# A change to a kernel

A Trainium2 kernel in raw Bass. Each change is traced through the code before it is run; then its result is given, and at the end why.

## The inputs

From the reference program:

~~~python
kernel_name = 'mk_cond_seq_d1_seqx_r4_af4df1'
~~~

The reference program's inputs, by name, type and shape:

~~~text
x: float32 [16, 256, 256]
cond_1024: float32 [16, 256]
L0_cond_ln_g: float32 [256]
L0_cond_ln_b: float32 [256]
L0_cond_Wg: float32 [256, 256]
L0_cond_bg: float32 [256]
L0_cond_Wb: float32 [256, 256]
L0_cond_bb: float32 [256]
L0_cond_Wqkv: float32 [768, 256]
L0_cond_bqkv: float32 [768]
L0_cond_Wp: float32 [256, 256]
L0_cond_bp: float32 [256]
L0_cond_W1: float32 [1024, 256]
L0_cond_b1: float32 [1024]
L0_cond_W2: float32 [256, 1024]
L0_cond_b2: float32 [256]
~~~

## The kernel

This version passes the check below. Parts that the changes do not touch are left out, as marked.

~~~python
from contextlib import ExitStack
import concourse.bass as bass
from concourse import mybir
F32 = mybir.dt.float32
F32R = mybir.dt.float32r
F16 = mybir.dt.float16
BF16 = mybir.dt.bfloat16
ALU = mybir.AluOpType
ACT = mybir.ActivationFunctionType
AX = mybir.AxisListType
P = 128
B, N, D, H = 16, 256, 256, 16
HD = D // H
KT = D // P
TT = N // P
HH = H // 2
EPS = 1e-5
MAX_ROW = P - 2
PART_ROW = (0, 4, 1, 5)
VC = 2 * HD
LAG = 3
PR = 8
# ... lines 23 to 29 stand in the diff
S_OT1, S_OT0 = 5, 13
def cond_block(nc, x, condT, vectors, WgT, WbT, WqkvT, WpT, bp, out):
    with ExitStack() as ctx:
        def sb(name, shape, dt=F32):
            return ctx.enter_context(nc.sbuf_tensor(name, shape, dt))
        def pb(name):
            return ctx.enter_context(nc.psum_tensor(name, [P, 512], F32))
        def sem(name):
            return ctx.enter_context(nc.semaphore(name))
        wqkv = sb("wqkv", [P, KT, 3 * D])
        wqkv_h = sb("wqkv_h", [P, KT, 3 * D], F32R)
        wqkv_l = sb("wqkv_l", [P, KT, 3 * D], F32R)
        wp = sb("wp", [P, KT, D])
        wp_h = sb("wp_h", [P, KT, D], F32R)
        wp_l = sb("wp_l", [P, KT, D], F32R)
        wg = sb("wg", [P, KT, D])
        wb = sb("wb", [P, KT, D])
        cond = sb("cond", [P, KT, B])
        vrows = sb("vrows", [7 * KT, P])
        vecs = sb("vecs", [P, 7, KT])
        row = sb("row", [1, D])
        bias_cols = sb("bias_cols", [P, KT, P])
        bias_b = sb("bias_b", [P, D])
# ... lines 53 to 60 stand in the diff
        gb_hl = sb("gb_hl", [P, 2 * D], F32R)
        pick = sb("pick", [P, B])
        pick_b = sb("pick_b", [P, P], F32R)
        xa = sb("xa", [P, NX, TT, D])
        stats = sb("stats", [P, TT, 6])
        mv = sb("mv", [P, TT, 2])
        pause = sb("pause", [P, 1])
        vare = sb("vare", [P, 2, TT])
# ... lines 69 to 76 stand in the diff
        qk_h = sb("qk_h", [P, 2, 2, 2, N], F32R)
        qk_l = sb("qk_l", [P, 2, 2, 2, N], F32R)
        qst = sb("qst", [P, 2, H, N], F32R)
        kst = sb("kst", [P, 2, H, N], F32R)
        v_st = sb("v_st", [P, 2, TT, H, VC])
# ... lines 82 to 94 left out
        h1b = sb("h1b", [P, TT, D])
        y = sb("y", [P, 2, TT, D])
        st_ps = [pb("st0"), pb("st1")]
# ... lines 98 to 126 stand in the diff
        gbl_ready = sem("gbl_ready")
        gb_zero = sem("gb_zero")
# ... lines 129 to 132 left out
        bias_done = sem("bias_done")
        bias_ready = sem("bias_ready")
        consts_ready = sem("consts_ready")
        v_step = sem("v_step")
        rstd_ready = sem("rstd_ready")
        xn_ready = sem("xn_ready")
        xdb_ready = sem("xdb_ready")
# ... lines 140 to 147 stand in the diff
        kh_ready = sem("kh_ready")
        ql_ready = sem("ql_ready")
        kl_ready = sem("kl_ready")
# ... lines 151 to 172 left out
        def wait(eng, s, value):
            if value > 0:
                eng.wait_ge(s, value)
        def raw(ap):
            return ap.bitcast(F32)
        def has(a):
            return 0 <= a < B
        def first(a):
            return a == 0
        def half(a):
            return a // 2
        def par(a):
# ... lines 185 to 191 stand in the diff
        out_t = out.rearrange("b (p t) d -> b p t d", p=P)
# ... lines 193 to 229 stand in the diff
                    sp.wait_ge(gbl_ready, 1)
                    sp.wait_ge(gb_zero, 1)
                    sp.dma_start(raw(gb_hl[B:2 * B, :]), raw(gb_l[:])).then_inc(gbl_in, 16)
# ... lines 233 to 238 stand in the diff
        @block.gpsimd
        def _(pool):
            pool.memset(ident[:], 0.0).then_inc(ident_zero, 1)
# ... lines 242 to 244 left out
            def maxima(a, g):
# ... lines 246 to 249 left out
                for r, m in ((0, m_h), (1, m_l)):
                    pool.dma_start(raw(qst[MAX_ROW + r:MAX_ROW + 1 + r, p, g * HH:(g + 1) * HH, :])
                                 .rearrange("a h (t n) -> a (h t) n", t=TT),
                                 raw(m[:, g, :])).then_inc(max_in[g][p], 16)
            def norm_x(a):
                wait(pool, rstd_ready, 1 * a + 1)
                wait(pool, xnT_done, 1 * a)
# ... lines 257 to 272 left out
            def step(b):
                for h in range(H):
                    if h == 4:
                        one, two = has(b + 3), has(b - 2)
                        if one:
                            wait(pool, v_step, 3 * (b + 3) + 3)
                            wait(pool, xn_ready, 1 * (b + 3))
                        if two:
                            wait(pool, ln2_step, 4 * (b - 2) + 3)
                            wait(pool, y_ready, 1 * (b - 2))
                        which = slice(0 if one else 1, 2 if two else 1)
                        pool.tensor_tensor(rstd[:, which], vare[:, which], minus_half[:, which],
                                           ALU.pow).then_inc(rstd_ready, 1)
                    if h == 2 and has(b - 2):
                        wait(pool, gb_done, 1 * (b - 3) + 1)
                        pool.tensor_copy(pick_b[:], pick[:, b - 2:b - 1].broadcast_to([P, P])).then_inc(pick_b_ready, 1)
                    if h == 3:
                        maxima(b, 1)
                    if h == 10:
                        maxima(b + 1, 0)
                    if h == 6 and has(b - 2):
                        wait(pool, gb_ready, 1 * (b - 2) + 1)
                        wait(pool, h1_ready, 1 * (b - 2) + 1)
                        wait(pool, y_ready, 1 * (b - 3) + 1)
# ... lines 297 to 315 stand in the diff
        def _(act):
            def high_h(a):
                if not has(a):
                    return
                wait(act, hT_ready, 1 * a + 1)
                wait(act, v_done, 1 * (a - 2) + 1)
                nc.scalar.activation(hT_h[:, par(a)], hT[:], ACT.Copy).then_inc(hTh_ready, 1)
            def high_max(a, g, ps):
                wait(act, mT_done, 2 * a + g + 1)
                wait(act, max_in[g][1 - par(a)], 32 * half(a - 1) + 32)
                nc.scalar.activation(m_h[:, g, :], ps[0:HH * TT, 0:P], ACT.Copy, scale=-1.0).then_inc(mh_ready, 1)
            def high_q(a):
                if not has(a):
                    return
                wait(act, q_done, 1 * a + 1)
                wait(act, stack_in[1][par(a)], 16 * NSTK * half(a))
                wait(act, stack_in[0][par(a)], 16 * NSTK * half(a))
                for g in range(KT):
                    o = nc.scalar.activation(qk_h[:, par(a), 0, g, :], m0[:, g * N:(g + 1) * N],
                                             ACT.Identity, bias=vecs[:, 4, g:g + 1])
                o.then_inc(qh_ready, 1)
            def high_k(a):
                if not has(a):
                    return
                wait(act, k_done, 1 * a + 1)
                for g in range(KT):
                    o = nc.scalar.activation(qk_h[:, par(a), 1, g, :], m1[:, g * N:(g + 1) * N],
                                             ACT.Identity, bias=vecs[:, 5, g:g + 1])
                o.then_inc(kh_ready, 1)
# ... lines 345 to 350 left out
            def step(b):
                for h in range(H):
# ... lines 353 to 368 left out
                    if h == S_AT + 1 and has(b - 1):
                        wait(act, attT_done, 1 * (b - 1) + 1)
                        wait(act, proj_done, 1 * (b - 2) + 1)
                        nc.scalar.activation(aT_h[:].rearrange("p k n -> p (k n)"), pv_ps[1][:],
                                             ACT.Copy).then_inc(aTh_ready, 1)
                    if h == S_VH and has(b + 1):
# ... lines 375 to 377 left out
                        nc.scalar.activation(v_st[:, par(a), :, :, 0:HD],
                                             m0[:].rearrange("p (t h d) -> p t h d", t=TT, h=H),
                                             ACT.Copy).then_inc(v_ready, 1)
# ... lines 381 to 396 stand in the diff
                        wait(act, st_done, i + 1)
# ... lines 398 to 413 stand in the diff
            def maximum(a, h):
                if not has(a):
                    return
                wait(dve, sa_done, 16 * a + h + 1)
                wait(dve, mT_done, 2 * (a - 2) + h // HH + 1)
# ... lines 419 to 423 left out
            def low_max(a, g):
                if not has(a):
                    return
                wait(dve, mh_ready, 2 * a + g + 1)
                dve.scalar_tensor_tensor(out=m_l[:, g, :], in0=(m1, pv_ps[0])[g][0:HH * TT, 0:P], scalar=-1.0,
                                         in1=m_h[:, g, :], op0=ALU.mult, op1=ALU.subtract).then_inc(ml_ready, 1)
            def normalise(a, g, stage):
# ... lines 431 to 436 left out
                if stage == 1:
                    wait(dve, rec_ready, 2 * a + g + 1)
                    wait(dve, attT_done, 1 * (a - 1) + 1)
                    dve.tensor_tensor(att[:, :, g * P:(g + 1) * P].rearrange("p t (h d) -> p t h d", h=HH),
                                      sums[:, :, :, 0:HD], rec[:, g].broadcast_to([P, TT, HH, HD]),
                                      ALU.mult).then_inc(att_ready, 1)
            def low_qk(a, t, ps, hi_ready, lo_ready):
                if not has(a):
                    return
                wait(dve, hi_ready, 1 * a + 1)
                if t == 0:
                    wait(dve, stack_in[1][par(a)], 16 * NSTK * half(a))
                    wait(dve, stack_in[0][par(a)], 16 * NSTK * half(a))
                for g in range(KT):
                    o = dve.scalar_tensor_tensor(out=qk_l[:, par(a), t, g, :], in0=ps[:, g * N:(g + 1) * N],
                                                 scalar=vecs[:, 4 + t, g:g + 1], in1=qk_h[:, par(a), t, g, :],
                                                 op0=ALU.add, op1=ALU.subtract)
                o.then_inc(lo_ready, 1)
            def norm1(a, stage):
# ... lines 456 to 462 stand in the diff
                if stage == 1:
                    wait(dve, v_step, 3 * a + 1)
                    dve.memset(pause[:], 0.0)
                    for t in range(TT):
                        o = dve.bn_aggr(mv[:, t, :], stats[:, t, :])
                    o.then_inc(v_step, 1)
                if stage == 2:
                    wait(dve, v_step, 3 * a + 2)
                    dve.tensor_scalar(vare[:, 0], mv[:, :, 1], EPS, None, ALU.add).then_inc(v_step, 1)
                if stage == 3:
                    wait(dve, rstd_ready, 1 * a + 1)
                    wait(dve, xnT_done, 1 * a)
                    for t in range(TT):
# ... lines 476 to 485 stand in the diff
                wait(dve, aTh_ready, 1 * a + 1)
                dve.tensor_tensor(aT_l[:].rearrange("p k n -> p (k n)"), pv_ps[1][:],
                                  aT_h[:].rearrange("p k n -> p (k n)"), ALU.subtract).then_inc(aTl_ready, 1)
            def residual(a, stage):
                if not has(a):
                    return
                if stage == 0:
# ... lines 493 to 495 left out
                    dve.tensor_tensor(h1[:].rearrange("p t n -> p (t n)"), m1[:],
                                      xbuf(a).rearrange("p t n -> p (t n)"), ALU.add).then_inc(h1_ready, 1)
# ... lines 498 to 508 left out
                if stage == 3:
                    wait(dve, ln2_step, 4 * a + 2)
                    dve.tensor_scalar(vare[:, 1], mv2[:, :, 1], EPS, None, ALU.add).then_inc(ln2_step, 1)
                if stage == 4:
                    wait(dve, y_out[par(a)], 16 * half(a))
# ... lines 514 to 518 left out
                if stage == 5:
                    wait(dve, ln2_step, 4 * a + 4)
                    wait(dve, rstd_ready, 1 * a + 6)
                    wait(dve, h1b_ready, 1 * a + 1)
                    for t in range(TT):
                        o = dve.scalar_tensor_tensor(out=y[:, par(a), t, :], in0=y[:, par(a), t, :],
                                                     scalar=rstd[:, 1, t:t + 1], in1=h1b[:, t, :],
# ... lines 526 to 544 stand in the diff
                    (1, 0): [lambda: residual(b - 2, 1)],
                    (2, 0): [lambda: residual(b - 2, 2)],
                    (2, 1): [lambda: low_max(b, 1)],
                    (3, 0): [lambda: residual(b - 2, 3), lambda: norm1(b + 3, 0)],
                    (3, 1): [lambda: norm1(b + 3, 1)],
                    (4, 1): [lambda: norm1(b + 3, 2)],
                    (5, 1): [lambda: low_qk(b + 2, 0, m0, qh_ready, ql_ready)],
                    (6, 0): [lambda: normalise(b - 1, 1, 0)],
                    (6, 1): [lambda: low_qk(b + 2, 1, m1, kh_ready, kl_ready)],
# ... lines 554 to 569 stand in the diff
                    maximum(b + 1, h)
                    for part in between.get((h, 1), []):
                        part()
            dve.memset(ones[:], 1.0).then_inc(consts_ready, 1)
            dve.memset(minus_half[:], -0.5).then_inc(consts_ready, 1)
# ... lines 575 to 602 stand in the diff
            def mm(o, l, r, start, stop):
                return nc.tensor.matmul(o, l, r, start=start, stop=stop)
            def parts(o, l_h, l_l, r_h, r_l, k):
                for n, (l, r) in enumerate(((l_h, r_h), (l_l, r_h), (l_h, r_l))):
                    last = mm(o, l, r, k == 0 and n == 0, k == KT - 1 and n == 2)
                return last
            def project_qk(a, t, ps, done, quarter):
                p, g, k = par(a), quarter // KT, quarter % KT
                c = t * D + g * P
                o = parts(ps[:, g * N:(g + 1) * N], wqkv_h[:, k, c:c + P], wqkv_l[:, k, c:c + P],
                          hT_h[:, p, k, :], hT_l[:, p, k, :], k)
                if quarter == 3:
                    o.then_inc(done, 1)
# ... lines 616 to 622 left out
            def project_out(quarter):
                t, k = quarter // KT, quarter % KT
                o = parts(m1[:, t * D:(t + 1) * D], aT_h[:, k, t * P:(t + 1) * P],
                          aT_l[:, k, t * P:(t + 1) * P], wp_h[:, k, :], wp_l[:, k, :], k)
                if quarter == 3:
                    o.then_inc(proj_done, 1)
            def scores_max(a, h):
# ... lines 630 to 637 stand in the diff
                for t in range(TT):
                    o = mm(sa_ps[h % 2][:, t * N:(t + 1) * N], qst[0:MAX_ROW, p, h, t * P:(t + 1) * P],
                           kst[0:MAX_ROW, p, h, :], True, True)
# ... lines 641 to 648 stand in the diff
                for t in range(TT):
                    o = mm(st_ps[h % 2][:, t * N:(t + 1) * N], kst[:, p, h, t * P:(t + 1) * P],
                           qst[:, p, h, :], True, True)
                o.then_inc(st_done, 1)
            def weigh(b, q):
                p, g, c = par(b), q // 2, q % 2 * N
                wait(pe, exp_done, 16 * b + 4 * q + 4)
# ... lines 656 to 662 stand in the diff
                    wait(pe, ml_ready, 2 * b + 2)
# ... lines 664 to 669 stand in the diff
                        o = mm(pv_ps[g][32 * j:32 * j + VC, c:c + N], v_st[:, p, k, h, :],
                               p32[:, h % PR, k * N:(k + 1) * N], k == 0, k == TT - 1)
# ... lines 672 to 681 left out
            def warm_up(n):
                for _ in range(n):
                    mm(sa_ps[1][:], zeros[:, 0:P], zeros[:], True, True)
            def transpose_max(a, g, ps):
                if not has(a):
# ... lines 687 to 704 stand in the diff
                        scores(b, h)
                    scores_max(b + 1, h)
                    a, j = (b, h - LAG) if h >= LAG else (b - 1, h - LAG + H)
# ... lines 708 to 710 left out
                        out_by_token(b - 1, 1)
                    if h == S_OT0:
# ... lines 713 to 718 stand in the diff
                            pe.wait_ge(gbl_in, 16)
                        wait(pe, pick_b_ready, 1 * (b - 2) + 1)
                        wait(pe, ml_ready, 2 * min(b, B - 1) + 2)
                        wait(pe, att_ready, 2 * min(b - 1, B - 1) + 1)
                        mm(pv_ps[0][:], pick_b[:], gb_hl[:], True, True).then_inc(gb_done, 1)
                    for quarter in [n for n in range(4) if Q_SLOTS[n] == h and has(b + 2) and not first(b + 1)]:
                        if quarter == 0:
                            wait(pe, hTl_ready, 1 * (b + 2) + 1)
                        project_qk(b + 2, 0, m0, q_done, quarter)
                    for quarter in [n for n in range(4) if K_SLOTS[n] == h and has(b + 2) and not first(b + 1)]:
                        if quarter == 0:
                            wait(pe, h1_ready, 1 * (b - 2) + 1)
                            wait(pe, kl_ready, 1 * (b + 1) + 1)
                        project_qk(b + 2, 1, m1, k_done, quarter)
                    if h == S_MT0 and has(b + 1):
                        wait(pe, h1_ready, 1 * (b - 2) + 1)
                        wait(pe, kl_ready, (1 * (b + 2) + 1) if has(b + 2) else B)
                        transpose_max(b + 1, 0, m1)
                    for quarter in [n for n in range(4) if V_SLOTS[n] == h and has(b + 1)]:
                        if quarter == 0:
                            wait(pe, ql_ready, (1 * (b + 2) + 1) if has(b + 2) else B)
# ... lines 740 to 748 left out
                    for quarter in [n for n in range(4) if P_SLOTS[n] == h and has(b - 1)]:
                        if quarter == 0 and first(b - 1):
                            pe.wait_ge(wpl_ready, 1)
                        if quarter == 0:
                            wait(pe, aTl_ready, 1 * (b - 1) + 1)
                            wait(pe, h1_ready, 1 * (b - 2) + 1)
                            wait(pe, kl_ready, (1 * (b + 2) + 1) if has(b + 2) else B)
# ... lines 756 to 779 stand in the diff
                for m in range(KT):
                    for k in range(KT):
# ... lines 782 to 792 stand in the diff
    import numpy as np
    from concourse.bass_utils import run_bass_kernel_spmd
# ... lines 795 to 818 left out
~~~

## The check

Each version is built for the chip and then run in the instruction-level simulator with its race detector on. The run must end, and the outputs must be finite and agree with the reference within bounds. A version can fail by a data race, a semaphore race, a deadlock, NaN or inf, wrong values, a read of memory that it has not written, or a refusal by the build. The simulator fills memory that was never written with NaN and refuses most reads of bytes that still belong to an earlier tile.

## Change 1, to the kernel above

~~~diff
--- before.py
+++ after.py
@@ -23,7 +23,8 @@
 Q_SLOTS, K_SLOTS, V_SLOTS, P_SLOTS = (0, 1, 3, 4), (1, 3, 4, 5), (7, 7, 8, 9), (11, 12, 13, 15)
 S_MT1, S_GB, S_AT, S_MT0, S_XT = 1, 3, 8, 8, 11
 S_QH, S_KH, S_VH = 5, 6, 10
-WARM = 14
+WARM = (9, 5)
+PIECE = 2
 NSTK = 8
 NX = 6
 S_O1, S_O0 = 3, 11
@@ -53,8 +54,7 @@
         ones = sb("ones", [P, N])
         ident = sb("ident", [P, P])
         zeros = sb("zeros", [P, 512], BF16)
-        gT = sb("gT", [P, KT, B])
-        bT = sb("bT", [P, KT, B])
+        gb_part = sb("gb_part", [P, KT, B])
         gfull = sb("gfull", [P, KT, B])
         bfull = sb("bfull", [P, KT, B])
         gb_l = sb("gb_l", [B, 2 * D], F32R)
@@ -69,8 +69,6 @@
         rstd = sb("rstd", [P, 2, TT])
         minus_half = sb("minus_half", [P, 2, TT])
         xn = sb("xn", [P, TT, D])
-        gcol = sb("gcol", [P, KT])
-        bcol = sb("bcol", [P, KT])
         hT = sb("hT", [P, KT, N])
         hT_h = sb("hT_h", [P, 2, KT, N], F32R)
         hT_l = sb("hT_l", [P, 2, KT, N], F32R)
@@ -98,29 +96,34 @@
         sa_ps = [pb("sa0"), pb("sa1")]
         pv_ps = [pb("pv0"), pb("pv1")]
         m0, m1 = pb("m0"), pb("m1")
-        small_in = sem("small_in")
-        wqkv_in = sem("wqkv_in")
+        cond_in = sem("cond_in")
+        row_in = sem("row_in")
+        wqk_in = sem("wqk_in")
+        wv_in = sem("wv_in")
         wp_in = sem("wp_in")
-        x_in = [sem("x_in0"), sem("x_in1")]
+        x_in = [sem(f"x_in{i}") for i in range(4)]
         stack_in = [[sem(f"stack_in{g}{p}") for p in range(2)] for g in range(2)]
         max_in = [[sem(f"max_in{g}{p}") for p in range(2)] for g in range(2)]
-        ones_in = sem("ones_in")
-        pad_zero = sem("pad_zero")
+        qpad_ready = sem("qpad_ready")
+        kpad_ready = sem("kpad_ready")
         y_out = [sem("y_out0"), sem("y_out1")]
         gbl_in = sem("gbl_in")
         ident_zero = sem("ident_zero")
         ident_ready = sem("ident_ready")
         zeros_ready = sem("zeros_ready")
         mx_zero = sem("mx_zero")
-        wqkvh_ready = sem("wqkvh_ready")
+        wqkh_ready = sem("wqkh_ready")
+        wvh_ready = sem("wvh_ready")
         wph_ready = sem("wph_ready")
-        wqkvl_ready = sem("wqkvl_ready")
+        wqkl_ready = sem("wqkl_ready")
+        wvl_ready = sem("wvl_ready")
+        v_ones_ready = sem("v_ones_ready")
         wpl_ready = sem("wpl_ready")
         vecT_done = sem("vecT_done")
         vecs_ready = sem("vecs_ready")
         bias_cols_ready = sem("bias_cols_ready")
         gammaT_done = sem("gammaT_done")
-        gT_ready = sem("gT_ready")
+        gbpart_ready = sem("gbpart_ready")
         gfull_ready = sem("gfull_ready")
         gbrow_done = sem("gbrow_done")
         gbh_ready = sem("gbh_ready")
@@ -140,8 +143,9 @@
         xnT_done = sem("xnT_done")
         hT_ready = sem("hT_ready")
         hTh_ready = sem("hTh_ready")
+        h_half = sem("h_half")
+        hh_half = sem("hh_half")
         hTl_ready = sem("hTl_ready")
-        gcol_ready = sem("gcol_ready")
         q_done = sem("q_done")
         k_done = sem("k_done")
         qh_ready = sem("qh_ready")
@@ -185,7 +189,7 @@
             return a % 2
         def xbuf(a):
             return xa[:, a % NX]
-        def steps(body, first=-2, last=B + 1):
+        def steps(body, first=-1, last=B + 1):
             for b in range(first, last):
                 body(b)
         x_t = x.rearrange("b (p t) d -> b p t d", p=P)
@@ -193,37 +197,41 @@
         block = ctx.enter_context(nc.Block())
         @block.sync
         def _(sp):
+            wqkv_t = WqkvT.rearrange("(k p) n -> p k n", p=P)
             sp.dma_start(xbuf(0), x_t[0]).then_inc(x_in[0], 16)
-            for dst, src in [
-                (vrows[:], vectors),
-                (cond[:], condT.rearrange("(k p) n -> p k n", p=P)),
-                (wg[:], WgT.rearrange("(k p) n -> p k n", p=P)),
-                (wb[:], WbT.rearrange("(k p) n -> p k n", p=P)),
-                (row[:], bp.rearrange("(a n) -> a n", a=1)),
-            ]:
-                sp.dma_start(dst, src).then_inc(small_in, 16)
-            sp.dma_start(wqkv[:], WqkvT.rearrange("(k p) n -> p k n", p=P)).then_inc(wqkv_in, 16)
+            sp.dma_start(vrows[:], vectors).then_inc(cond_in, 16)
+            sp.dma_start(cond[:], condT.rearrange("(k p) n -> p k n", p=P)).then_inc(cond_in, 16)
+            sp.dma_start(wqkv[:, :, 0:2 * D], wqkv_t[:, :, 0:2 * D]).then_inc(wqk_in, 16)
             sp.dma_start(xbuf(1), x_t[1]).then_inc(x_in[1], 16)
             sp.dma_start(wp[:], WpT.rearrange("(k p) n -> p k n", p=P)).then_inc(wp_in, 16)
-            sp.wait_ge(consts_ready, 2)
-            sp.wait_ge(pad_zero, 4)
-            sp.dma_start(raw(kst[MAX_ROW:P]).rearrange("r p h n -> r (p h n)"), ones[:, 0:P]).then_inc(ones_in, 16)
+            sp.dma_start(row[:], bp.rearrange("(a n) -> a n", a=1)).then_inc(row_in, 16)
+            sp.dma_start(wqkv[:, :, 2 * D:3 * D], wqkv_t[:, :, 2 * D:3 * D]).then_inc(wv_in, 16)
+            sp.dma_start(xbuf(2), x_t[2]).then_inc(x_in[2], 16)
+            sp.dma_start(xbuf(3), x_t[3]).then_inc(x_in[3], 16)
             def stack(a, g, t):
                 if not has(a):
                     return
                 wait(sp, st_done, 16 * (a - 2) + HH * (g + 1))
-                wait(sp, (ql_ready, kl_ready)[t], 1 * a + 1)
+                if a < 2 and t == 0:
+                    sp.wait_ge(qpad_ready, 2 * a + g + 1)
+                if a < 2 and t == 1:
+                    sp.wait_ge(kpad_ready, a + 1)
                 s, p = stack_in[g][par(a)], par(a)
                 dst, hi, lo = (qst, kst)[t], qk_h[:, p, t, g, :], qk_l[:, p, t, g, :]
-                for r, src in zip(PART_ROW, (hi, lo, hi, lo) if t == 0 else (hi, hi, lo, lo)):
-                    sp.dma_start(raw(dst[r:P:P // HD, p, g * HH:(g + 1) * HH, :]), raw(src)).then_inc(s, 16)
+                wait(sp, (qh_ready, kh_ready)[t], 1 * a + 1)
+                for n in (0, 2) if t == 0 else (0, 1):
+                    sp.dma_start(raw(dst[PART_ROW[n]:P:P // HD, p, g * HH:(g + 1) * HH, :]), raw(hi)).then_inc(s, 16)
+                wait(sp, (ql_ready, kl_ready)[t], 1 * a + 1)
+                for n in (1, 3) if t == 0 else (2, 3):
+                    sp.dma_start(raw(dst[PART_ROW[n]:P:P // HD, p, g * HH:(g + 1) * HH, :]), raw(lo)).then_inc(s, 16)
             def step(b):
-                stack(b + 1, 1, 0)
-                stack(b + 1, 1, 1)
-                if has(b + 4):
+                if not first(b + 1):
+                    stack(b + 1, 1, 0)
+                    stack(b + 1, 1, 1)
+                if has(b + 4) and has(b):
                     wait(sp, xn_ready, 1 * (b + 2) + 1)
                     wait(sp, h1_ready, 1 * (b - 2) + 1)
-                    sp.dma_start(xbuf(b + 4), x_t[b + 4]).then_inc(x_in[par(b + 4)], 16)
+                    sp.dma_start(xbuf(b + 4), x_t[b + 4]).then_inc(x_in[(b + 4) % 4], 16)
                 stack(b + 2, 0, 0)
                 stack(b + 2, 0, 1)
                 if first(b + 1):
@@ -233,6 +241,8 @@
                 if has(b - 2):
                     wait(sp, y_ready, 1 * (b - 2) + 1)
                     sp.dma_start(out_t[b - 2], y[:, par(b - 2)]).then_inc(y_out[par(b - 2)], 16)
+            stack(0, 0, 0)
+            stack(0, 1, 0)
             steps(step, last=B + 2)
             for p in range(2):
                 sp.wait_ge(y_out[p], 16 * (B // 2))
@@ -297,19 +307,36 @@
                         pool.tensor_tensor(h1b[:], h1[:],
                                            gb[:, D:2 * D].rearrange("p (a n) -> p a n", a=1)
                                            .broadcast_to([P, TT, D]), ALU.add).then_inc(h1b_ready, 1)
-                    if h == 7 and has(b + 3) and not first(b + 3):
+                    if h == 7 and has(b + 3):
                         norm_x(b + 3)
                     if h == 9 and has(b - 1):
                         add_bias(b - 1)
                     if h == 13:
                         low_h(b + 3)
+            def ones_k(p, first_h, last_h):
+                for h in range(first_h, last_h, PIECE):
+                    o = pool.memset(raw(kst[:, p, h:h + PIECE, :]).rearrange("p h n -> p (h n)"), 1.0)
+                return o
+            def rstd_x(a):
+                pool.wait_ge(v_step, 3 * a + 3)
+                pool.tensor_tensor(rstd[:, 0], vare[:, 0], minus_half[:, 0], ALU.pow).then_inc(rstd_ready, 1)
+            ones_k(0, 0, 6)
+            rstd_x(0)
+            pool.wait_ge(xn_ready, 1)
+            ones_k(0, 6, H).then_inc(kpad_ready, 1)
             pool.memset(mx[:].rearrange("p a g c -> p (a g c)"), 0.0).then_inc(mx_zero, 1)
             pool.memset(raw(gb_hl[:]), 0.0).then_inc(gb_zero, 1)
             pool.wait_ge(ident_ready, 1)
             pool.tensor_tensor(pick[:], ident[:, 0:B], ident[:, B:2 * B], ALU.add).then_inc(pick_ready, 1)
-            pool.memset(raw(kst[:, 0]), 0.0).then_inc(pad_zero, 1)
-            step(-3)
-            pool.memset(raw(kst[:, 1]), 0.0).then_inc(pad_zero, 1)
+            ones_k(1, 0, 6)
+            rstd_x(1)
+            ones_k(1, 6, H).then_inc(kpad_ready, 1)
+            pool.memset(v_st[:, :, :, :, HD:VC].rearrange("p a t h d -> p (a t h) d"), D ** 0.5).then_inc(v_ones_ready, 1)
+            pool.wait_ge(wvh_ready, 1)
+            pool.tensor_tensor(wqkv_l[:, :, 2 * D:3 * D], wqkv[:, :, 2 * D:3 * D], wqkv_h[:, :, 2 * D:3 * D],
+                               ALU.subtract).then_inc(wvl_ready, 1)
+            pool.wait_ge(wph_ready, 1)
+            pool.tensor_tensor(wp_l[:], wp[:], wp_h[:], ALU.subtract).then_inc(wpl_ready, 1)
             pool.wait_ge(pick_ready, 1)
             steps(step, last=B + 2)
         @block.scalar
@@ -381,16 +408,14 @@
                     if h == S_XT + 1 and has(b + 3):
                         a = b + 3
                         wait(act, xnT_done, 1 * a + 1)
-                        wait(act, gcol_ready, 1 * a + 1)
                         wait(act, hTl_ready, 1 * a)
                         for k in range(KT):
                             o = nc.scalar.activation(hT[:, k, :], m0[:, k * N:(k + 1) * N], ACT.Identity,
-                                                     bias=bcol[:, k:k + 1], scale=gcol[:, k:k + 1])
+                                                     bias=bfull[:, k, a:a + 1], scale=gfull[:, k, a:a + 1])
                         o.then_inc(hT_ready, 1)
                     if h == S_XT + 2:
                         high_h(b + 3)
-                    if h == 15 and first(b + 2):
-                        high_q(1)
+                    if h == 4 and first(b + 1):
                         high_k(1)
                     if has(b):
                         i = 16 * b + h
@@ -398,16 +423,48 @@
                         if h % 4 == 0:
                             wait(act, pv_done, 4 * b + h // 4 + 1 - PR // 4)
                         nc.scalar.activation(p32[:, h % PR, :], st_ps[h % 2][:], ACT.Exp).then_inc(exp_done, 1)
+            def clear_q(p, g):
+                nc.scalar.activation(qst[:, p, HH * g:HH * (g + 1), :].rearrange("p h n -> p (h n)"),
+                                     ones[:, 0:1].broadcast_to([P, HH * N]), ACT.Copy, scale=0.0).then_inc(qpad_ready, 1)
+            def high_h_direct(a):
+                wait(act, xnT_done, 1 * a + 1)
+                act.wait_ge(gfull_ready, 1)
+                for k in range(KT):
+                    if k == 1:
+                        wait(act, h_half, 1 * a + 1)
+                    nc.scalar.activation(hT_h[:, par(a), k, :], st_ps[k][:, 0:N], ACT.Identity,
+                                         bias=bfull[:, k, a:a + 1],
+                                         scale=gfull[:, k, a:a + 1]).then_inc((hh_half, hTh_ready)[k], 1)
+            def stack_k0(g):
+                for lo, ready in ((0, kh_ready), (1, kl_ready)):
+                    act.wait_ge(ready, 1)
+                    for r in PART_ROW[2 * lo:2 * lo + 2]:
+                        act.dma_start(raw(kst[r:P:P // HD, 0, g * HH:(g + 1) * HH, :]),
+                                      raw((qk_h, qk_l)[lo][:, 0, 1, g, :])).then_inc(stack_in[g][0], 16)
+            for dst, src in ((wg, WgT), (wb, WbT)):
+                act.dma_start(dst[:], src.rearrange("(k p) n -> p k n", p=P)).then_inc(cond_in, 16)
             act.wait_ge(consts_ready, 1)
-            for p in range(2):
-                nc.scalar.activation(qst[:, p].rearrange("p h n -> p (h n)"),
-                                     ones[:, 0:1].broadcast_to([P, H * N]), ACT.Copy, scale=0.0).then_inc(pad_zero, 1)
-            act.wait_ge(wqkv_in, 16)
-            nc.scalar.activation(wqkv_h[:], wqkv[:], ACT.Copy).then_inc(wqkvh_ready, 1)
-            step(-3)
+            clear_q(0, 0)
+            clear_q(0, 1)
+            act.wait_ge(wqk_in, 16)
+            nc.scalar.activation(wqkv_h[:, :, 0:2 * D], wqkv[:, :, 0:2 * D], ACT.Copy).then_inc(wqkh_ready, 1)
+            high_h_direct(0)
+            clear_q(1, 0)
+            act.wait_ge(vecs_ready, 1)
+            high_q(0)
+            high_k(0)
+            act.wait_ge(kpad_ready, 1)
+            stack_k0(0)
+            high_h_direct(1)
+            stack_k0(1)
+            act.wait_ge(wv_in, 16)
+            nc.scalar.activation(wqkv_h[:, :, 2 * D:3 * D], wqkv[:, :, 2 * D:3 * D], ACT.Copy).then_inc(wvh_ready, 1)
+            high_q(1)
+            clear_q(1, 1)
             act.wait_ge(wp_in, 16)
             nc.scalar.activation(wp_h[:], wp[:], ACT.Copy).then_inc(wph_ready, 1)
-            act.wait_ge(vecs_ready, 1)
+            act.wait_ge(bias_done, 1)
+            nc.scalar.activation(bias_b[:], pv_ps[1][:, 0:D], ACT.Copy).then_inc(bias_ready, 1)
             steps(step, last=B + 2)
         @block.vector
         def _(dve):
@@ -456,7 +513,7 @@
                 if not has(a):
                     return
                 if stage == 0:
-                    wait(dve, x_in[par(a)], 16 * (half(a) + 1))
+                    wait(dve, x_in[a % 4], 16 * (a // 4 + 1))
                     for t in range(TT):
                         o = dve.bn_stats(stats[:, t, :], xbuf(a)[:, t, :])
                     o.then_inc(v_step, 1)
@@ -476,10 +533,17 @@
                         o = dve.tensor_scalar(xn[:, t, :], xbuf(a)[:, t, :], mv[:, t, 0:1], rstd[:, 0, t:t + 1],
                                               ALU.subtract, ALU.mult)
                     o.then_inc(xn_ready, 1)
-                if stage == 4:
-                    wait(dve, hT_ready, 1 * a)
-                    dve.tensor_copy(gcol[:], gfull[:, :, a])
-                    dve.tensor_copy(bcol[:], bfull[:, :, a]).then_inc(gcol_ready, 1)
+            def h_direct(a):
+                wait(dve, xnT_done, 1 * a + 1)
+                for k in (1, 0):
+                    if k == 0:
+                        wait(dve, hh_half, 1 * a + 1)
+                    dve.tensor_scalar(hT[:, k, :], st_ps[k][:, 0:N], gfull[:, k, a:a + 1], bfull[:, k, a:a + 1],
+                                      ALU.mult, ALU.add).then_inc((hT_ready, h_half)[k], 1)
+            def low_h_direct(a):
+                wait(dve, hTh_ready, 1 * a + 1)
+                wait(dve, hT_ready, 1 * a + 1)
+                dve.tensor_tensor(hT_l[:, par(a)], hT[:], hT_h[:, par(a)], ALU.subtract).then_inc(hTl_ready, 1)
             def low_att(a):
                 if not has(a):
                     return
@@ -526,19 +590,11 @@
                                                      op0=ALU.mult, op1=ALU.add)
                     o.then_inc(y_ready, 1)
             def set_up_rows():
-                dve.wait_ge(vecs_ready, 1)
-                for k in range(KT):
-                    o = dve.tensor_scalar(bias_cols[:, k, :], ones[:, 0:P], vecs[:, 6, k:k + 1], D ** -0.5, ALU.mult, ALU.mult)
-                o.then_inc(bias_cols_ready, 1)
                 dve.wait_ge(gbrow_done, 1)
                 dve.wait_ge(gb_zero, 1)
-                dve.tensor_copy(gb_hl[0:B, :], st_ps[0][0:B, :]).then_inc(gbh_ready, 1)
+                dve.tensor_copy(gb_hl[0:B, :], pv_ps[0][0:B, :]).then_inc(gbh_ready, 1)
                 dve.wait_ge(gbh_ready, 1)
-                dve.tensor_tensor(gb_l[:], st_ps[0][0:B, :], gb_hl[0:B, :], ALU.subtract).then_inc(gbl_ready, 1)
-                dve.wait_ge(wph_ready, 1)
-                dve.tensor_tensor(wp_l[:], wp[:], wp_h[:], ALU.subtract).then_inc(wpl_ready, 1)
-                dve.wait_ge(bias_done, 1)
-                dve.tensor_copy(bias_b[:], st_ps[1][:, 0:D]).then_inc(bias_ready, 1)
+                dve.tensor_tensor(gb_l[:], pv_ps[0][0:B, :], gb_hl[0:B, :], ALU.subtract).then_inc(gbl_ready, 1)
             def step(b):
                 between = {
                     (0, 0): [lambda: residual(b - 2, 0)],
@@ -554,16 +610,16 @@
                     (7, 0): [lambda: normalise(b - 1, 1, 1)],
                     (8, 1): [lambda: residual(b - 2, 4)],
                     (9, 1): [lambda: low_max(b + 1, 0), lambda: low_att(b - 1)],
-                    (10, 1): [lambda: residual(b - 2, 5), lambda: norm1(b + 3, 4)],
+                    (10, 1): [lambda: residual(b - 2, 5)],
                     (14, 0): [lambda: normalise(b, 0, 0)],
                     (14, 1): [lambda: normalise(b, 0, 1)],
                 }
-                if first(b + 2):
-                    between[(12, 1)] = [set_up_rows]
-                    between[(15, 0)] = [lambda: low_qk(1, 0, m0, qh_ready, ql_ready)]
-                    between[(15, 1)] = [lambda: low_qk(1, 1, m1, kh_ready, kl_ready)]
                 if first(b + 1):
-                    del between[(5, 1)], between[(6, 1)]
+                    for slot in ((3, 0), (3, 1), (4, 1), (5, 1), (6, 1), (9, 1)):
+                        del between[slot]
+                    between[(1, 0)] = [lambda: low_qk(1, 0, m0, qh_ready, ql_ready)]
+                    between[(5, 0)] = [lambda: low_qk(1, 1, m1, kh_ready, kl_ready)]
+                    between[(9, 0)] = [lambda: low_max(0, 0)]
                 for h in range(H):
                     for part in between.get((h, 0), []):
                         part()
@@ -575,28 +631,41 @@
             dve.memset(zeros[:], 0.0).then_inc(zeros_ready, 1)
             for stage in range(3):
                 norm1(0, stage)
-            dve.memset(v_st[:, :, :, :, HD:VC].rearrange("p a t h d -> p (a t h) d"), D ** 0.5).then_inc(consts_ready, 1)
-            dve.wait_ge(small_in, 16 * 5)
             norm1(0, 3)
             dve.wait_ge(vecT_done, 1)
             dve.tensor_copy(vecs[:].rearrange("p v k -> p (v k)"), pv_ps[0][:, 0:7 * KT]).then_inc(vecs_ready, 1)
             dve.wait_ge(gammaT_done, 1)
             dve.wait_ge(vecs_ready, 1)
+            for c, dst in ((1, gb_part), (0, gfull)):
+                for k in range(KT):
+                    o = dve.tensor_scalar(dst[:, k, :], pv_ps[1][:, 16 * k:16 * k + B], vecs[:, 2, k:k + 1],
+                                          vecs[:, c, k:k + 1], ALU.add, ALU.mult)
+                if c:
+                    o.then_inc(gbpart_ready, 1)
+            dve.wait_ge(gbpart_ready, 1)
             for k in range(KT):
-                dve.tensor_scalar(gT[:, k, :], pv_ps[1][:, 16 * k:16 * k + B], vecs[:, 2, k:k + 1], None, ALU.add)
-                o = dve.tensor_scalar(bT[:, k, :], pv_ps[1][:, 32 + 16 * k:32 + 16 * k + B], vecs[:, 3, k:k + 1],
-                                      None, ALU.add)
-            o.then_inc(gT_ready, 1)
-            dve.wait_ge(gT_ready, 1)
-            for k in range(KT):
-                dve.tensor_scalar(gfull[:, k, :], gT[:, k, :], vecs[:, 0, k:k + 1], None, ALU.mult)
-                o = dve.scalar_tensor_tensor(out=bfull[:, k, :], in0=gT[:, k, :], scalar=vecs[:, 1, k:k + 1],
-                                             in1=bT[:, k, :], op0=ALU.mult, op1=ALU.add)
+                o = dve.scalar_tensor_tensor(out=bfull[:, k, :], in0=pv_ps[1][:, 32 + 16 * k:32 + 16 * k + B],
+                                             scalar=vecs[:, 3, k:k + 1], in1=gb_part[:, k, :], op0=ALU.add, op1=ALU.add)
             o.then_inc(gfull_ready, 1)
             dve.wait_ge(gfull_ready, 1)
-            norm1(0, 4)
-            dve.wait_ge(wqkvh_ready, 1)
-            dve.tensor_tensor(wqkv_l[:], wqkv[:], wqkv_h[:], ALU.subtract).then_inc(wqkvl_ready, 1)
+            h_direct(0)
+            low_h_direct(0)
+            dve.wait_ge(wqkh_ready, 1)
+            dve.tensor_tensor(wqkv_l[:, :, 0:2 * D], wqkv[:, :, 0:2 * D], wqkv_h[:, :, 0:2 * D],
+                              ALU.subtract).then_inc(wqkl_ready, 1)
+            for stage in range(3):
+                norm1(1, stage)
+            low_qk(0, 0, m0, qh_ready, ql_ready)
+            norm1(1, 3)
+            low_qk(0, 1, m1, kh_ready, kl_ready)
+            for k in range(KT):
+                o = dve.tensor_scalar(bias_cols[:, k, :], ones[:, 0:P], vecs[:, 6, k:k + 1], D ** -0.5, ALU.mult, ALU.mult)
+            o.then_inc(bias_cols_ready, 1)
+            h_direct(1)
+            low_h_direct(1)
+            set_up_rows()
+            for stage in range(3):
+                norm1(2, stage)
             steps(step, last=B + 2)
         @block.tensor
         def _(pe):
@@ -630,8 +699,6 @@
                 if not has(a):
                     return
                 p = par(a)
-                if first(a) and h == 0:
-                    pe.wait_ge(ones_in, 16)
                 if h % HH == 0:
                     wait(pe, stack_in[h // HH][p], 16 * NSTK * (half(a) + 1))
                 wait(pe, max_done, 16 * a + h - 1)
@@ -641,8 +708,6 @@
                 o.then_inc(sa_done, 1)
             def scores(b, h):
                 p = par(b)
-                if first(b) and h < 2:
-                    pe.wait_ge(bias_ready, 1)
                 if h % HH == 0:
                     wait(pe, max_in[h // HH][p], 32 * (half(b) + 1))
                 wait(pe, exp_done, 16 * b + h - 1)
@@ -656,7 +721,7 @@
                 if q == 0:
                     wait(pe, v_ready, 1 * b + 1)
                 if q == 0 and first(b):
-                    pe.wait_ge(consts_ready, 3)
+                    pe.wait_ge(v_ones_ready, 1)
                 if q % 2 == 0:
                     wait(pe, att_ready, 2 * b + g - 1)
                 if q == 0:
@@ -664,6 +729,8 @@
                     wait(pe, gb_ready, 1 * (b - 2) + 1)
                 if q == 2:
                     wait(pe, aTl_ready, 1 * b)
+                if q == 2 and first(b):
+                    pe.wait_ge(bias_ready, 1)
                 for k in range(TT):
                     for j in range(4):
                         h = 4 * q + j
@@ -687,18 +754,44 @@
                     return
                 wait(pe, max_done, 16 * a + HH * (g + 1))
                 nc.tensor.transpose(ps[:, 0:P], mx[:, par(a), g, :], ident[:]).then_inc(mT_done, 1)
-            def set_up_rows():
+            def rows_gb():
                 pe.wait_ge(gfull_ready, 1)
                 for i, w in enumerate((gfull, bfull)):
                     for k in range(KT):
-                        o = nc.tensor.transpose(st_ps[0][0:B, (2 * i + k) * P:(2 * i + k + 1) * P], w[:, k, :],
+                        o = nc.tensor.transpose(pv_ps[0][0:B, (2 * i + k) * P:(2 * i + k + 1) * P], w[:, k, :],
                                                 ident[:])
                 o.then_inc(gbrow_done, 1)
+            def rows_bias():
                 pe.wait_ge(wp_in, 16)
+                pe.wait_ge(row_in, 16)
                 pe.wait_ge(bias_cols_ready, 1)
                 for k in range(KT):
-                    mm(st_ps[1][:, 0:D], bias_cols[:, k, :], wp[:, k, :], k == 0, False)
-                mm(st_ps[1][:, 0:D], ones[0:1, 0:P], row[:], False, True).then_inc(bias_done, 1)
+                    mm(pv_ps[1][:, 0:D], bias_cols[:, k, :], wp[:, k, :], k == 0, False)
+                mm(pv_ps[1][:, 0:D], ones[0:1, 0:P], row[:], False, True).then_inc(bias_done, 1)
+            def turn_x(a):
+                wait(pe, xn_ready, 1 * a + 1)
+                for t in range(TT):
+                    for k in range(KT):
+                        c = t * P + (0 if a < 2 else k * N)
+                        o = nc.tensor.transpose((st_ps[k] if a < 2 else m0)[:, c:c + P],
+                                                xn[:, t, k * P:(k + 1) * P], ident[:])
+                o.then_inc(xnT_done, 1)
+            def project_first():
+                for t, ps in ((0, m0), (1, m1)):
+                    for l, r in ((wqkv_h, hT_h), (wqkv_h, hT_l)):
+                        for g in range(KT):
+                            c = t * D + g * P
+                            for k in range(KT):
+                                mm(ps[:, g * N:(g + 1) * N], l[:, k, c:c + P], r[:, 0, k, :],
+                                   r is hT_h and g == 0 and k == 0, False)
+                pe.wait_ge(wqkl_ready, 1)
+                for t, ps, done in ((0, m0, q_done), (1, m1, k_done)):
+                    for g in range(KT):
+                        c = t * D + g * P
+                        for k in range(KT):
+                            o = mm(ps[:, g * N:(g + 1) * N], wqkv_l[:, k, c:c + P], hT_h[:, 0, k, :],
+                                   False, g == KT - 1 and k == KT - 1)
+                    o.then_inc(done, 1)
             def step(b):
                 for h in range(H):
                     if has(b):
@@ -713,6 +806,8 @@
                         out_by_token(b, 0)
                     if h == S_MT1 and has(b):
                         wait(pe, att_ready, 2 * (b - 1) + 1)
+                        if first(b):
+                            pe.wait_ge(gbl_ready, 1)
                         transpose_max(b, 1, pv_ps[0])
                     if h == S_GB and has(b - 2):
                         if first(b - 2):
@@ -756,24 +851,15 @@
                             wait(pe, ml_ready, 2 * min(b + 1, B - 1) + 1)
                         project_out(quarter)
                     if h == S_XT and has(b + 3):
-                        wait(pe, xn_ready, 1 * (b + 3) + 1)
                         wait(pe, v_ready, 1 * (b + 1) + 1)
-                        if first(b + 2):
-                            pe.wait_ge(ql_ready, 1)
-                        for t in range(TT):
-                            for k in range(KT):
-                                o = nc.tensor.transpose(m0[:, k * N + t * P:k * N + (t + 1) * P],
-                                                        xn[:, t, k * P:(k + 1) * P], ident[:])
-                        o.then_inc(xnT_done, 1)
-                    if h == S_XT and first(b + 2):
-                        set_up_rows()
-                        wait(pe, hTl_ready, 2)
-                        wait(pe, kl_ready, 1)
-                        for quarter in range(4):
-                            project_qk(1, 0, m0, q_done, quarter)
-                        for quarter in range(4):
-                            project_qk(1, 1, m1, k_done, quarter)
-            pe.wait_ge(small_in, 16 * 5)
+                        turn_x(b + 3)
+                    if h < 4 and first(b + 1):
+                        if h == 0:
+                            pe.wait_ge(kl_ready, 1)
+                        project_qk(1, 1, m1, k_done, h)
+            pe.wait_ge(zeros_ready, 1)
+            warm_up(WARM[0])
+            pe.wait_ge(cond_in, 16 * 4)
             pe.wait_ge(ident_ready, 1)
             nc.tensor.transpose(pv_ps[0][:, 0:7 * KT], vrows[:], ident[0:7 * KT, 0:7 * KT]).then_inc(vecT_done, 1)
             for w, c in ((wg, 0), (wb, 32)):
@@ -782,11 +868,19 @@
                         o = mm(pv_ps[1][:, c + 16 * m:c + 16 * m + B], w[:, k, m * P:(m + 1) * P], cond[:, k, :],
                                k == 0, k == KT - 1)
             o.then_inc(gammaT_done, 1)
-            step(-3)
-            pe.wait_ge(zeros_ready, 1)
-            warm_up(WARM)
-            pe.wait_ge(wqkvl_ready, 1)
-            pe.wait_ge(consts_ready, 2)
+            turn_x(0)
+            warm_up(WARM[1])
+            pe.wait_ge(wqkh_ready, 1)
+            pe.wait_ge(hTl_ready, 1)
+            project_first()
+            rows_gb()
+            turn_x(1)
+            rows_bias()
+            pe.wait_ge(ql_ready, 1)
+            pe.wait_ge(hTl_ready, 2)
+            for quarter in range(4):
+                project_qk(1, 0, m0, q_done, quarter)
+            pe.wait_ge(wvl_ready, 1)
             steps(step, last=B + 2)
 def kernel(**inputs):
     import concourse.bacc as bacc
~~~

### Trace

1. Hunks in order.
 - Constants: `WARM` becomes a pair, `PIECE = 2`. SBUF: `gb_part` replaces `gT`, `bT`; `gcol`, `bcol` go. Semaphores are split (`cond_in`, `row_in`, `wqk_in`, `wv_in`, four `x_in`, `qpad_ready`, `kpad_ready`, `h_half`, `hh_half`).
 - `steps` starts at -1.
 - SP: split weight loads, x 0..3 loaded at the start, `stack` sends high parts before low parts.
 - Pool: `ones_k` fills `kst`, plus `rstd_x`, the V and P low weights, and the `v_st` ones.
 - ACT: `clear_q`, `high_h_direct`, `stack_k0`, bias copy.
 - DVE: `h_direct`, `low_h_direct`, norm of 0, 1, 2 in set-up, new slots in step(-1).
 - PE: `turn_x`, `project_first`, `rows_gb` in `pv_ps[0]`, `rows_bias` in `pv_ps[1]`, removed waits on `ones_in`, `consts_ready`, and `bias_ready` moved into `weigh`.

2. Does padding with ones alter scores? `PART_ROW` is (0,4,1,5), stride P//HD = 8, so residues 2, 3, 6, 7 are unused. `clear_q` zeros all `qst` rows, so ones in `kst` meet zeros there. Rows 126 and 127 have residues 6 and 7; they carry the maxima in `qst` and need ones in `kst`. `ones_k(p,0,6)` covers heads 0..5 and `ones_k(p,6,H)` heads 6..15. The values hold.

3. Pad counts. ACT issues `clear_q` as (0,0), (0,1), (1,0), (1,1), giving 1, 2, 3, 4. `stack` waits `2 * a + g + 1`: 1, 2, 3, 4. `kpad_ready` is 1 for half 0 and 2 for half 1; SP waits `a + 1`, and ACT waits 1 before `stack_k0`. Step(-1) skips stack(0,1,·), and those parts are sent by `stack(0, 1, 0)` and `stack_k0(1)`. `stack_in[g][0]` collects 4 + 4 DMAs = 128 = 16*NSTK. Rows for K: hi to 0, 4 and lo to 1, 5 in both versions; Q: hi 0, 1 and lo 4, 5. Two queues feed one semaphore, but every wait is for the full 128. The next increments, stack(2), wait `st_done` of batch 0, which followed that full count.

4. `x_in`: a=0..3 fill four semaphores to 16. Step(0) loads a=4 on `x_in[0]`, waited as 16*(4//4+1)=32. The last, a=15, comes in step(11), value 64 on `x_in[3]`. Slot 0 is reused for a=6 in step(2), after `h1_ready` 1. Each index is loaded once.

5. Direct h path. `turn_x(0)` writes `st_ps[0]` and `st_ps[1]`, columns 0:256. ACT reads bank st0 while DVE, looping (1, 0), reads st1. DVE k=1 increments `h_half`, which ACT awaits before st1; ACT k=0 increments `hh_half`, which DVE awaits before st0. The Trainium skill's PSUM page says even two readers on one bank and quadrant collide, so the exchange matters; the crossed waits keep them apart with no cycle. `turn_x(1)` waits `xn_ready` 2, which DVE gives after `low_h_direct(0)`, itself behind `hTh_ready` 1. scores(0) comes after `hTl_ready` 2, so both read sets are over.

6. Statistics. DVE gives `v_step` 3, 6, 9 in set-up. `rstd_x(0)`, `rstd_x(1)` and step(-1) h=4 make `rstd_ready` 1, 2, 3. norm1(1,2) overwrites `vare` after norm1(0,3) waited `rstd_ready` 1; norm1(2,2) comes after norm1(1,3) waited 2. Pool `norm_x(2)` waits `rstd_ready` 3 and `xnT_done` 2. Could norm1(3,1) overwrite `mv` before `norm_x(2)` reads it? It follows maximum(1,0) on DVE, needing `sa_done` 17, issued by PE after `turn_x(2)`, which waited `xn_ready` 3. Ordered. `minus_half` is read by Pool behind `v_step` 3, raised by a DVE instruction later than that memset on a strict FIFO.

7. `project_first`: on m0 only the hT_h, g=0, k=0 matmul starts. It clears the bank; g=1, k=0 finds clear bits and overwrites; all later ones add. The three products high-high, high-low, low-high are each summed over k = 0, 1. m1 likewise. Does g=0 lacking a stop matter? The PSUM page states last_mm has no observable effect on hardware; here the last matmul in each bank, g=1, k=1, carries the stop, and `done` comes after the last write. Low weights are awaited by `wqkl_ready`, `hT_l` by `hTl_ready` 1.

8. Bank reuse in set-up. `rows_gb` writes pv0 after `gfull_ready`, behind the `vecs` copy. DVE reads it after `gbrow_done`; `transpose_max(0,1,pv_ps[0])` awaits `gbl_ready`. `rows_bias` writes pv1 after DVE finished its gamma reads; ACT copies on `bias_done`; weigh q=2 awaits `bias_ready` before reusing pv1, and q=0 uses pv0. `ones` for the bias matmul is behind `bias_cols_ready`, whose producer reads `ones`. `row` has `row_in`. m0 is rewritten for batch 1 after `ql_ready` 1, m1 after `kl_ready` 1.

9. Affine algebra: `gb_part` = (ps+v2)*v1, `gfull` = (ps+v2)*v0, `bfull` = psb+v3+`gb_part`. The old bfull was gT*v1+bT; equal. `gbpart_ready` closes the DVE read.

10. Deadlock. ACT: wqkv_h, high_h(0), q0, k0, stack_k0(0), high_h(1), V weights, q1, P weights, bias. PE: project_first, rows_gb, turn_x(1), rows_bias, q1, `wvl_ready`. `turn_x(1)` needs DVE norm1(1,3) after low_qk(0,0), which needs only q0. rows_bias needs `bias_cols_ready`, after low_qk(0,1) and before h_direct(1). ACT's high_h(1) needs turn_x(1) only. Pool needs `wvh_ready`, ahead of ACT's wait for q1. `wvl_ready` depends on no later PE work. No cycle.

11. Step(-1): PE projects K(1) at h=0..3, ACT high_k(1) at h=4, DVE low_qk(1,1) at (5,0). PE at h=3 needs `max_done` 2, given before (5,0). `transpose_max(0,0,m1)` at h=8 needs `kl_ready` 2 and `max_done` 8, available before DVE's (9,0) low_max. The ACT line issuing high_max is left out. The deleted slots exist in the dictionary and their batch work was done in set-up.

12. Remaining pieces. `hTl_ready` goes 1, 2 by DVE, then 3 by Pool, with ACT's hT(2) waiting 2 between. high_q(2) waits 128 on both stack semaphores, protecting `qk_h[0]` from ACT's K DMAs. `v_ones_ready` covers `v_st` columns HD:VC. `bias_b` on Pool in step(1) is behind maxima(1,1), hence behind PE's `bias_ready` wait. Space shrinks. Pool touches only SBUF.

13. The riskiest new access is the pair of crossed reads of st0 and st1; `wait(act, h_half, ...)` and `wait(dve, hh_half, ...)` close it. No printed line leads to a failure, so a pass is forecast, with residual doubt over the left-out lines.

Verdict before the run: it passes the check (chance of passing: 85 in 100).

### Result

The version passed the check. It also gave the right result on a Trainium2 chip.

## Why change 1 passed

A near version failed with a semaphore race:

~~~text
SemaphoreRace: SP (I-60) increments semaphore 105:x_in0 from 16 to 32 and is not ordered after DVE (I-2159)'s wait for it >= 16, which can be met by SP (I-52) (incremented it to 16) and also by this update: on hardware the wait may pass after either.
~~~

From that version to this one (the hunks that bear on the fault; 13 others are left out):

~~~diff
--- before.py
+++ after.py
@@ -102,5 +102,5 @@
         wv_in = sem("wv_in")
         wp_in = sem("wp_in")
-        x_in = [sem("x_in0"), sem("x_in1")]
+        x_in = [sem(f"x_in{i}") for i in range(4)]
         stack_in = [[sem(f"stack_in{g}{p}") for p in range(2)] for g in range(2)]
         max_in = [[sem(f"max_in{g}{p}") for p in range(2)] for g in range(2)]
@@ -205,6 +207,6 @@
             sp.dma_start(row[:], bp.rearrange("(a n) -> a n", a=1)).then_inc(row_in, 16)
             sp.dma_start(wqkv[:, :, 2 * D:3 * D], wqkv_t[:, :, 2 * D:3 * D]).then_inc(wv_in, 16)
-            sp.dma_start(xbuf(2), x_t[2]).then_inc(x_in[0], 16)
-            sp.dma_start(xbuf(3), x_t[3]).then_inc(x_in[1], 16)
+            sp.dma_start(xbuf(2), x_t[2]).then_inc(x_in[2], 16)
+            sp.dma_start(xbuf(3), x_t[3]).then_inc(x_in[3], 16)
             def stack(a, g, t):
                 if not has(a):
@@ -230,5 +232,5 @@
                     wait(sp, xn_ready, 1 * (b + 2) + 1)
                     wait(sp, h1_ready, 1 * (b - 2) + 1)
-                    sp.dma_start(xbuf(b + 4), x_t[b + 4]).then_inc(x_in[par(b + 4)], 16)
+                    sp.dma_start(xbuf(b + 4), x_t[b + 4]).then_inc(x_in[(b + 4) % 4], 16)
                 stack(b + 2, 0, 0)
                 stack(b + 2, 0, 1)
@@ -510,5 +514,5 @@
                     return
                 if stage == 0:
-                    wait(dve, x_in[par(a)], 16 * (half(a) + 1))
+                    wait(dve, x_in[a % 4], 16 * (a // 4 + 1))
                     for t in range(TT):
                         o = dve.bn_stats(stats[:, t, :], xbuf(a)[:, t, :])
~~~

The riskiest place is the opening x loads. SP issues `xbuf(0)`, `xbuf(1)`, `xbuf(2)` and `xbuf(3)` with no wait between 0 and 2. The near version put batches 0 and 2 on `x_in[0]`. Its message says SP I-60 raises `x_in0` from 16 to 32 and is not ordered after DVE I-2159's wait for 16, which I-52 or I-60 can meet. I-52 is likely the `xbuf(0)` load and I-60 the `xbuf(2)` load. The rule comes from the message. The Trainium skill's page on DMA gives the chip's side: two DMAs in flight on one semaphore can fill each other's count, so a wait may pass before the first has landed.

Here `x_in[2]` and `x_in[3]` take the later two loads, and DVE waits `x_in[a % 4]` for `16 * (a // 4 + 1)`, which is 16 for batches 0 to 3. The next use of `x_in[0]` is batch 4 in step(0), behind `wait(sp, xn_ready, 1 * (b + 2) + 1)`, value 3. Batch 0's normalised x is the first count of `xn_ready` and follows DVE's wait for batch 0, so the increment to 32 is ordered after it. The same holds for each later reuse: batch b + 4 waits for `xn_ready` b + 3.

The trace in hindsight. The forecast was right, but step 4 closed `x_in` on values and "Each index is loaded once"; it never ordered the increment to 32 after the wait for 16 or after the increment to 16 that this wait counted. Step 13 called another access the riskiest.

Step 10, "needs turn_x(1) only": false; `high_h_direct(1)` also waits `gfull_ready` 1 and `h_half` 2. These waits add no cycle.

Step 11, "their batch work was done in set-up": true for three of six deleted slots. `low_qk` for batch 1 runs in step(-1) at (1, 0) and (5, 0), `low_max(0, 0)` at (9, 0).

Steps 6, 11 and 12 leaned on left-out lines (`norm_x`, `high_max`, `maxima`, `add_bias`). The pass settles these for the simulator, and the chip gave the right result.

To carry over. When a change issues several loads up front, check for each semaphore that every DMA increment which an earlier wait does not count is ordered after that wait or after the increments that this wait counted, and find the wait that orders it.
